# A change to a kernel

A Trainium2 kernel in raw Bass. Each change is traced through the code before it is run; then its result is given, and at the end why.

## The inputs

From the reference program:

~~~python
kernel_name = 'mk_rec_standalone_d1_rec_r8_21c91a'
~~~

The reference program's inputs, by name, type and shape:

~~~text
r_dense: float32 [512, 13]
r_sparse_idx: int32 [512, 26]
L0_rec_emb_tables: float32 [26, 12500, 64]
L0_rec_dw1: float32 [13, 64]
L0_rec_db1: float32 [64]
L0_rec_dw2: float32 [64, 64]
L0_rec_db2: float32 [64]
L0_rec_ow1: float32 [2079, 512]
L0_rec_ob1: float32 [512]
L0_rec_ow2: float32 [512, 256]
L0_rec_ob2: float32 [256]
L0_rec_ow3: float32 [256, 128]
L0_rec_ob3: float32 [128]
L0_rec_ow4: float32 [128, 1]
L0_rec_ob4: float32 [1]
~~~

## The kernel

This version passes the check below. Lines that stand in the diff are not repeated here, as marked.

~~~python
from contextlib import ExitStack
import concourse.bass as bass
from concourse import mybir
B = 512
NF = 26
V = 12500
D = 64
ND = 13
NE = NF + 1
H1, H2, H3 = 512, 256, 128
P = 128
TILES = B // P
LAST = TILES - 1
FIELD_CHUNKS = NF // 2
# ... lines 15 to 20 stand in the diff
DENSE_PLACE = SLOTS - 1
IDLE_PLACE = 2 * SLOTS - 1
# ... lines 23 to 39 stand in the diff
OW4 = OW3 + 2 * H3
OB2, OB3, OB4 = OW4 + 1, OW4 + 3, OW4 + 4
SMALL_COLS = OW4 + 5
F32 = mybir.dt.float32
I32 = mybir.dt.int32
ACT = mybir.ActivationFunctionType
ALU = mybir.AluOpType
def place(field):
    return EVEN_PLACE + field // 2 if field % 2 == 0 else ODD_PLACES[field // 2]
def build(nc, idx, tables, dense_pack, small_pack, w1, out):
    with ExitStack() as ctx:
        def sb(name, shape, dt=F32):
            return ctx.enter_context(nc.sbuf_tensor(name, shape, dt))
        def ps(name, shape):
            return ctx.enter_context(nc.psum_tensor(name, shape, F32))
        def sem(name):
            return ctx.enter_context(nc.semaphore(name))
        idx_raw = sb("idx_raw", [P, TILES, NF], I32)
        idx_wrap = sb("idx_wrap", [P, TILES, NF], I32)
# ... lines 59 to 73 stand in the diff
        y = sb("y", [1, B])
        ident = small[:, IDENT:IDENT + P]
        ow2 = small[:, OW2:OW2 + 4 * H2].rearrange("p (k n) -> p k n", k=4)
        ow3 = small[:, OW3:OW3 + 2 * H3].rearrange("p (k n) -> p k n", k=2)
# ... lines 78 to 85 stand in the diff
        idx_step = sem("idx_step")
        rows_ready = sem("rows_ready")
        rows_done = sem("rows_done")
        dense_in = sem("dense_in")
        small_in = sem("small_in")
# ... lines 91 to 104 stand in the diff
        acc_done = sem("acc_done")
        z1_done = sem("z1_done")
# ... lines 107 to 131 stand in the diff
            if g == 2:
                return bank.rearrange("p (h s b) -> p h s b", h=2, s=2)
            return bank.rearrange("p (c b) -> p c b", b=P)
# ... lines 135 to 151 stand in the diff
            sp.dma_start(idx_raw[:, 1:TILES, :], idx[:, 1:TILES, :]).then_inc(later_idx_in, 16)
# ... lines 153 to 163 stand in the diff
        def _(pool):
            nc.gpsimd.iota(table_base[:], pattern=[[0, TILES], [V, NF]], base=0,
                           channel_multiplier=0).then_inc(base_made, 1)
            pool.wait_ge(rows_ready, 1)
            for t in range(TILES):
                if t == 1:
# ... lines 170 to 183 stand in the diff
            nc.tensor.matmul(dense_mm1, dense_sb[0:ND, DENSE_W1:DENSE_W1 + D],
                             dense_sb[0:ND, DENSE_X:DENSE_X + B], start=True, stop=True).then_inc(dense_mm, 1)
            pe.wait_ge(dense_act, 1)
# ... lines 187 to 243 stand in the diff
                    pe.wait_ge(z1_done, t + step + 1)
# ... lines 245 to 311 stand in the diff
            act.dma_start(small[:], small_pack).then_inc(small_in, 16)
            act.wait_ge(dense_in, 16)
            act.wait_ge(dense_mm, 1)
# ... lines 315 to 370 stand in the diff
            def row_numbers(n, tiles, done):
                nc.vector.tensor_scalar(idx_wrap[:, tiles, :], idx_raw[:, tiles, :], 0, V, ALU.is_lt, ALU.mult) \
                  .then_inc(idx_step, 1)
                dve.wait_ge(idx_step, n + 1)
                nc.vector.scalar_tensor_tensor(idx_pos[:, tiles, :], idx_raw[:, tiles, :], -V,
                                               idx_wrap[:, tiles, :], ALU.max, ALU.add).then_inc(idx_step, 1)
                dve.wait_ge(idx_step, n + 2)
                dve.wait_ge(base_made, 1)
                nc.vector.scalar_tensor_tensor(rows[:, tiles, :], idx_pos[:, tiles, :], V - 1,
                                               table_base[:, tiles, :], ALU.min, ALU.add).then_inc(done, 1)
            row_numbers(0, slice(0, 1), rows_ready)
            dve.wait_ge(later_idx_in, 16)
# ... lines 383 to 432 stand in the diff
        return np.asarray(inputs[name])
    ow1 = given("L0_rec_ow1")
    w1 = np.zeros((P, CHUNKS, H1), ow1.dtype)
    fields = ow1[D:NE * D].reshape(FIELD_CHUNKS, P, H1)
    w1[:, 0:FIELD_CHUNKS] = fields.transpose(1, 0, 2)
    places = [DENSE_PLACE, *(place(s) for s in range(NF))]
    for g in range(1, NE):
# ... lines 440 to 448 stand in the diff
    dense_pack[:, DENSE_W2:DENSE_W2 + D] = given("L0_rec_dw2")
    dense_pack[:, DENSE_B1] = given("L0_rec_db1")
    dense_pack[:, DENSE_B2] = given("L0_rec_db2")
    small = np.zeros((P, SMALL_COLS), ow1.dtype)
    small[:, IDENT:IDENT + P] = np.eye(P, dtype=ow1.dtype)
    small[:, OW2:OW2 + 4 * H2] = given("L0_rec_ow2").reshape(4, P, H2).transpose(1, 0, 2).reshape(P, -1)
    small[:, OW3:OW3 + 2 * H3] = given("L0_rec_ow3").reshape(2, P, H3).transpose(1, 0, 2).reshape(P, -1)
    small[:, OW4:OW4 + 1] = given("L0_rec_ow4")
    small[:, OB2:OB2 + 2] = given("L0_rec_ob2").reshape(2, P).T
    small[:, OB3] = given("L0_rec_ob3")
    small[0, OB4] = given("L0_rec_ob4")[0]
    idx = given("r_sparse_idx").reshape(TILES, P, NF).transpose(1, 0, 2)
    return {
        "idx": np.ascontiguousarray(idx),
        "tables": given("L0_rec_emb_tables").reshape(NF * V, D),
        "dense_pack": dense_pack,
        "small_pack": small,
        "w1": w1,
    }
def kernel(**inputs):
    import concourse.bacc as bacc
    from concourse.bass_utils import run_bass_kernel_spmd
    nc = bacc.Bacc("TRN2", target_bir_lowering=False, num_devices=1)
    arrays = lay_out(inputs)
    args = [nc.dram_tensor(name, a.shape, mybir.dt.from_np(a.dtype), kind="ExternalInput").ap()
            for name, a in arrays.items()]
    out = nc.dram_tensor("out", (1, B), F32, kind="ExternalOutput").ap()
    build(nc, *args, out)
    got = run_bass_kernel_spmd(nc, [arrays], core_ids=[0])
    return got.results[0]["out"].reshape(B, 1)
~~~

## The check

Each version is built for the chip and then run in the instruction-level simulator with its race detector on. The run must end, and the outputs must be finite and agree with the reference within bounds. A version can fail by a data race, a semaphore race, a deadlock, NaN or inf, wrong values, a read of memory that it has not written, or a refusal by the build. The simulator fills memory that was never written with NaN and refuses most reads of bytes that still belong to an earlier tile.

## Change 1, to the kernel above

~~~diff
--- before.py
+++ after.py
@@ -15,6 +15,8 @@
 QUAD = 32
 GROUPS = [(0, 4), (4, 8), (8, 12), (12, 13)]
 NG = len(GROUPS)
+COLUMN_TILES = [0, 2]
+MATRIX_TILES = [1, 3]
 SLOTS = 7
 QUAD_SLOTS = [6, 6, 7, 7]
 PLACES = 4 * SLOTS
@@ -23,17 +25,37 @@
 EVEN_PLACE = 2 * SLOTS
 ODD_PLACES = [0, 1, 2, 3, 7, 8, 9, 10, 4, 5, 11, 12, 27]
 ONES_ROW = PLACES
-CHUNKS = FIELD_CHUNKS + SLOTS
+GROUP = P // 4
+HALF = GROUP // 2
+WHOLE_CHUNKS = 7
+def pair_steps():
+    steps, column = [], 0
+    for c in range(FIELD_CHUNKS):
+        for g, n in ([(2 * c, 2)] if c < WHOLE_CHUNKS else [(2 * c, 1), (2 * c + 1, 1)]):
+            steps.append((c, g, n, g + n, column))
+            column += n * (g + n)
+    return steps, column
+STEPS, COLUMNS = pair_steps()
+STEPS_UP_TO = [sum(1 for step in STEPS if step[0] <= c) for c in range(FIELD_CHUNKS)]
+PARTS = 3
+PART = (COLUMNS + PARTS - 1) // PARTS
+PRODUCT = max(n * rows for _, _, n, rows, _ in STEPS)
+PRODUCTS = 3
+SLOT_CHUNK = FIELD_CHUNKS
+COLUMN_CHUNK = SLOT_CHUNK + SLOTS
+CONST_CHUNK = COLUMN_CHUNK + PARTS
+CHUNKS = CONST_CHUNK + 1
 W_GROUP = 4
 W_GROUPS = CHUNKS // W_GROUP
-GROUP = P // 4
-HALF = GROUP // 2
-EARLY = LAST * P
-ECHOES = 3
-LAG = 2
+PACE = 192
+HELD_TILE = 2
+HOLDS = [7, 10]
+UNPACED_FROM = 18
 Z1_STEPS = [(0, 1), (1, 2), (2, 4)]
 K1 = H1 // P
 LAYER2_STEPS = [[(0, 0)], [(0, 1), (1, 0), (1, 1)], [(0, 2), (0, 3), (1, 2), (1, 3)]]
+ALL_OF_LAYER2 = [[(m, k) for m in range(2) for k in range(K1)]]
+PART_SAMPLES = [slice(0, 2 * P), slice(2 * P, 3 * P), slice(3 * P, 4 * P)]
 DENSE_X, DENSE_W1, DENSE_W2, DENSE_B1, DENSE_B2 = 0, B, B + D, B + 2 * D, B + 2 * D + 1
 DENSE_COLS = B + 2 * D + 2
 IDENT, OW2, OW3 = 0, P, P + 4 * H2
@@ -59,15 +81,20 @@
         idx_pos = sb("idx_pos", [P, TILES, NF], I32)
         table_base = sb("table_base", [P, TILES, NF], I32)
         rows = sb("rows", [P, TILES, NF], I32)
-        gathered = sb("gathered", [P, TILES, NF, D])
+        gathered = sb("gathered", [P, TILES, NE, D])
+        pace = sb("pace", [P, TILES * NF, PACE], mybir.dt.uint8)
         dense_sb = sb("dense_sb", [D, DENSE_COLS])
         small = sb("small", [P, SMALL_COLS])
         dense_h = sb("dense_h", [D, B])
-        dense_emb = sb("dense_emb", [D, B])
+        dense_emb = sb("dense_emb", [D + 1, B])
         w = sb("w", [P, CHUNKS, H1])
-        emb = sb("emb", [P, B, PLACES])
-        pairs = sb("pairs", [P, TILES, SLOTS, P])
-        z1 = sb("z1", [P, TILES, H1])
+        features = sb("features", [P, len(COLUMN_TILES), FIELD_CHUNKS, P])
+        product = sb("product", [P, PRODUCTS, PRODUCT, D])
+        columns = sb("columns", [P, len(COLUMN_TILES), COLUMNS])
+        columns_t = sb("columns_t", [PART, len(COLUMN_TILES), PARTS, P])
+        emb = sb("emb", [P, len(MATRIX_TILES) * P, PLACES])
+        pairs = sb("pairs", [P, len(MATRIX_TILES), SLOTS, P])
+        z1 = sb("z1", [P, 2, H1])
         z1t = sb("z1t", [P, K1, B])
         z2t = sb("z2t", [P, H2 // P, B])
         z3t = sb("z3t", [P, B])
@@ -78,8 +105,10 @@
         ow4 = small[:, OW4:OW4 + 1]
         turned = [ps(f"turned{i}", [P, 512]) for i in range(2)]
         inter = [ps(f"inter{i}", [P, 512]) for i in range(2)]
-        acc = [ps(f"acc{t}", [P, H1]) for t in range(TILES)]
+        acc = [ps(f"acc{i}", [P, H1]) for i in range(2)]
+        current = [ps(f"current{i}", [P, 512]) for i in range(2)]
         dense_mm1, dense_mm2 = inter[0][0:D, :], inter[1][0:D, :]
+        dense_turned = current[0][:, 0:len(COLUMN_TILES) * D]
         idx_in = sem("idx_in")
         later_idx_in = sem("later_idx_in")
         base_made = sem("base_made")
@@ -91,14 +120,22 @@
         w_in = [sem(f"w_in{i}") for i in range(W_GROUPS)]
         dense_mm = sem("dense_mm")
         dense_act = sem("dense_act")
+        dense_turn = sem("dense_turn")
+        dense_rows = sem("dense_rows")
         ones_set = sem("ones_set")
-        group_in = [[sem(f"group_in{t}_{g}") for g in range(NG)] for t in range(TILES)]
-        gathers_issued = sem("gathers_issued")
-        echo = sem("echo")
+        chunk_in = {t: [sem(f"chunk_in{t}_{c}") for c in range(FIELD_CHUNKS)] for t in COLUMN_TILES}
+        group_in = {t: [sem(f"group_in{t}_{g}") for g in range(NG)] for t in MATRIX_TILES}
+        gathers_held = sem("gathers_held")
         group_turned = sem("group_turned")
         kept_act = sem("kept_act")
         kept_dve = sem("kept_dve")
         dense_placed = sem("dense_placed")
+        current_set = sem("current_set")
+        multiplied = sem("multiplied")
+        summed = sem("summed")
+        columns_turn = sem("columns_turn")
+        columns_act = sem("columns_act")
+        columns_dve = sem("columns_dve")
         inter_done = sem("inter_done")
         moved_act = sem("moved_act")
         moved_dve = sem("moved_dve")
@@ -107,25 +144,30 @@
         z1_turn = sem("z1_turn")
         z1t_done = sem("z1t_done")
         z2_mm = sem("z2_mm")
-        z2_act = sem("z2_act")
-        z2_dve = sem("z2_dve")
+        z2_first = sem("z2_first")
+        z2_second = sem("z2_second")
         z3_mm = sem("z3_mm")
-        z3_act = sem("z3_act")
+        z3_done = sem("z3_done")
         y_mm = sem("y_mm")
         y_done = sem("y_done")
         y_out = sem("y_out")
         block = ctx.enter_context(nc.Block())
         def tile_of(t):
             return slice(t * P, (t + 1) * P)
+        def emb_tile(t):
+            i = MATRIX_TILES.index(t)
+            return slice(i * P, (i + 1) * P)
         def evens(t, g):
             c0, c1 = GROUPS[g]
-            return emb[:, tile_of(t), EVEN_PLACE + c0:EVEN_PLACE + c1].rearrange("p b c -> p c b")
+            if t in COLUMN_TILES:
+                return features[:, COLUMN_TILES.index(t), c0:c1, :]
+            return emb[:, emb_tile(t), EVEN_PLACE + c0:EVEN_PLACE + c1].rearrange("p b c -> p c b")
         def odds(t, g):
             c0, c1 = GROUPS[g]
             if g == 2:
-                return emb[0:D, tile_of(t), 0:2 * SLOTS].rearrange("p b (h s) -> p h s b", s=SLOTS)[:, :, 4:6, :]
+                return emb[0:D, emb_tile(t), 0:2 * SLOTS].rearrange("p b (h s) -> p h s b", s=SLOTS)[:, :, 4:6, :]
             first = ODD_PLACES[c0]
-            return emb[0:D, tile_of(t), first:first + c1 - c0].rearrange("p b c -> p c b")
+            return emb[0:D, emb_tile(t), first:first + c1 - c0].rearrange("p b c -> p c b")
         def turned_odds(g):
             c0, c1 = GROUPS[g]
             bank = turned[g % 2][D:P, 0:(c1 - c0) * P]
@@ -135,17 +177,30 @@
         def turned_all(g):
             c0, c1 = GROUPS[g]
             return turned[g % 2][:, 0:(c1 - c0) * P].rearrange("p (c b) -> p c b", b=P)
+        def two_rows(t, c):
+            return gathered[:, t, 1 + 2 * c:3 + 2 * c, :].rearrange("p f d -> p (f d)")
         def move(copy, t, k, quads):
+            i = MATRIX_TILES.index(t)
             for j in quads:
                 first = j * GROUP + k * HALF
                 for q in range(4):
                     top = QUAD_SLOTS[q]
                     src = inter[k][QUAD * j:QUAD * j + PLACES, 0:HALF * PLACES] \
                         .rearrange("p (n g) -> p g n", g=PLACES)[:, SLOTS * q:SLOTS * q + top, :]
-                    last = copy(pairs[QUAD * q:QUAD * q + PLACES, t, 0:top, first:first + HALF], src)
+                    last = copy(pairs[QUAD * q:QUAD * q + PLACES, i, 0:top, first:first + HALF], src)
             return last
+        def column_part(k):
+            return slice(k * PART, min((k + 1) * PART, COLUMNS))
+        def columns_turned(k):
+            part = column_part(k)
+            return inter[0][0:part.stop - part.start, k * P:(k + 1) * P]
         def z1_bank(t, step):
-            return (inter[0], inter[1], turned[0])[step] if t == LAST else acc[t]
+            return (inter[0], inter[1], turned[0])[step] if t == LAST else acc[t % 2]
+        z2_banks = [[inter[1][:, 0:2 * P], inter[1][:, 2 * P:4 * P]],
+                    [acc[0][:, 0:P], acc[0][:, P:2 * P]],
+                    [current[0][:, 0:P], current[1][:, 0:P]]]
+        z3_banks = [inter[1][:, 0:2 * P], acc[0][:, 2 * P:3 * P], turned[1][:, 0:P]]
+        y_banks = [inter[1][0:1, 2 * P:4 * P], acc[0][0:1, 3 * P:4 * P], inter[0][0:1, 0:P]]
         @block.sync
         def _(sp):
             sp.dma_start(idx_raw[:, 0:1, :], idx[:, 0:1, :]).then_inc(idx_in, 16)
@@ -153,11 +208,7 @@
             for g in range(W_GROUPS):
                 groups = slice(g * W_GROUP, (g + 1) * W_GROUP)
                 sp.dma_start(w[:, groups, :], w1[:, groups, :]).then_inc(w_in[g], 16)
-            for n in range(TILES * NF - LAG):
-                sp.wait_ge(gathers_issued, n + 1)
-                for _ in range(ECHOES):
-                    sp.sem_inc(echo, 1)
-            sp.wait_ge(y_done, 2)
+            sp.wait_ge(y_done, 3)
             sp.dma_start(out, y[:]).then_inc(y_out, 16)
             sp.wait_ge(y_out, 16)
         @block.gpsimd
@@ -170,14 +221,17 @@
                     pool.wait_ge(rows_done, 1)
                 for g, (c0, c1) in enumerate(GROUPS):
                     for s in range(2 * c0, 2 * c1):
-                        n = t * NF + s
-                        if n >= LAG:
-                            pool.wait_ge(echo, ECHOES * (n - LAG + 1))
+                        held = t == HELD_TILE and s in HOLDS
+                        landed = chunk_in[t][s // 2] if t in COLUMN_TILES else group_in[t][g]
                         pool.indirect_dma_start(
-                            out=gathered[:, t, s, :], out_offset=None, in_=tables,
+                            out=gathered[:, t, 1 + s, :], out_offset=None, in_=tables,
                             in_offset=bass.IndirectOffsetOnAxis(ap=rows[:, t, s:s + 1], axis=0),
-                            engine_sem=gathers_issued,
-                        ).then_inc(group_in[t][g], 16)
+                            engine_sem=gathers_held if held else None,
+                        ).then_inc(landed, 16)
+                        if held:
+                            pool.wait_ge(inter_done, HOLDS.index(s) + 1)
+                        elif t < LAST or s < UNPACED_FROM:
+                            nc.gpsimd.memset(pace[:, t * NF + s, :], 0)
         @block.tensor
         def _(pe):
             pe.wait_ge(dense_in, 16)
@@ -187,57 +241,96 @@
             nc.tensor.matmul(dense_mm2, dense_sb[:, DENSE_W2:DENSE_W2 + D],
                              dense_h[:], start=True, stop=True).then_inc(dense_mm, 1)
             pe.wait_ge(small_in, 16)
+            pe.wait_ge(dense_act, 2)
+            for i, t in enumerate(COLUMN_TILES):
+                mm = nc.tensor.transpose(dense_turned[:, i * D:(i + 1) * D], dense_emb[0:D, tile_of(t)],
+                                         ident[0:D, 0:D])
+            mm.then_inc(dense_turn, 1)
             def turn(t, g):
                 c0, c1 = GROUPS[g]
-                pe.wait_ge(group_in[t][g], 2 * (c1 - c0) * 16)
+                if t in COLUMN_TILES:
+                    for c in range(c0, c1):
+                        pe.wait_ge(chunk_in[t][c], 2 * 16)
+                else:
+                    pe.wait_ge(group_in[t][g], 2 * (c1 - c0) * 16)
                 if g >= 2:
                     kept(t, g - 2)
                 elif t:
                     kept(t - 1, g + 2)
                 for c in range(c0, c1):
-                    mm = nc.tensor.transpose(turned[g % 2][:, (c - c0) * P:(c - c0 + 1) * P],
-                                             gathered[:, t, 2 * c:2 * c + 2, :].rearrange("p f d -> p (f d)"), ident)
+                    mm = nc.tensor.transpose(turned[g % 2][:, (c - c0) * P:(c - c0 + 1) * P], two_rows(t, c), ident)
                 if t == LAST and g == NG - 1:
-                    moved(t - 1)
-                    mm = nc.tensor.transpose(inter[0][:, 0:P],
-                                             gathered[:, t, 2 * c0:2 * c0 + 2, :].rearrange("p f d -> p (f d)"), ident)
+                    pe.wait_ge(columns_dve, 1)
+                    mm = nc.tensor.transpose(inter[0][:, 0:P], two_rows(t, c0), ident)
                 mm.then_inc(group_turned, 1)
             def kept(t, g):
-                pe.wait_ge(kept_dve if g % 2 else kept_act, t * 2 + g // 2 + 1)
+                pe.wait_ge(kept_act, t * NG + g + 1)
                 if t == LAST and g == NG - 1:
-                    pe.wait_ge(kept_act, t * 2 + 3)
+                    pe.wait_ge(kept_dve, 1)
             def field_products(t, g, chunks=None):
                 if t == 0:
                     pe.wait_ge(w_in[g], 16)
                 kept(t, g)
                 for c in range(*(chunks or GROUPS[g])):
-                    nc.tensor.matmul(acc[t][:], emb[:, tile_of(t), place(2 * c)], w[:, c, :],
-                                     start=(c == 0), stop=False)
+                    stationary = features[:, COLUMN_TILES.index(t), c, :] if t in COLUMN_TILES \
+                        else emb[:, emb_tile(t), place(2 * c)]
+                    nc.tensor.matmul(acc[t % 2][:], stationary, w[:, c, :], start=(c == 0), stop=False)
+            def dense_product(t):
+                if t == 0:
+                    pe.wait_ge(ones_set, 3)
+                    pe.wait_ge(w_in[CONST_CHUNK // W_GROUP], 16)
+                nc.tensor.matmul(acc[t % 2][:], dense_emb[:, tile_of(t)], w[0:D + 1, CONST_CHUNK, :],
+                                 start=False, stop=False)
             def interactions(t, k):
                 if k == 0:
-                    if t == 0:
-                        pe.wait_ge(dense_placed, 1)
-                    kept(t, 2)
+                    pe.wait_ge(dense_placed, 1)
                     kept(t, 3)
-                    if t:
-                        moved(t - 1)
+                    if t == 1:
+                        pe.wait_ge(columns_act, 1)
+                    else:
+                        pe.wait_ge(columns_dve, 1)
+                if t == LAST and k == 1:
+                    pe.wait_ge(y_done, 1)
+                if t < LAST:
+                    pe.wait_ge(gathers_held, k + 1)
                 for n in range(HALF):
                     for j in range(4):
-                        b = t * P + j * GROUP + k * HALF + n
+                        b = emb_tile(t).start + j * GROUP + k * HALF + n
                         mm = nc.tensor.matmul(inter[k][QUAD * j:QUAD * j + PLACES, n * PLACES:(n + 1) * PLACES],
                                               emb[0:D, b, :], emb[0:D, b, :], start=True, stop=True)
                 mm.then_inc(inter_done, 1)
-            def moved(t):
-                pe.wait_ge(moved_act, t + 1)
-                pe.wait_ge(moved_dve, t + 1)
             def pair_product(t):
+                if t == 1:
+                    for g in range(SLOT_CHUNK // W_GROUP, (COLUMN_CHUNK - 1) // W_GROUP + 1):
+                        pe.wait_ge(w_in[g], 16)
+                pe.wait_ge(moved_act, MATRIX_TILES.index(t) + 1)
+                if t == LAST:
+                    pe.wait_ge(moved_dve, 1)
+                for s in range(SLOTS):
+                    mm = nc.tensor.matmul(acc[t % 2][:], pairs[:, MATRIX_TILES.index(t), s, :], w[:, SLOT_CHUNK + s, :],
+                                          start=False, stop=(s == SLOTS - 1))
+                mm.then_inc(acc_done, 1)
+            def columns_to_rows(t):
+                i = COLUMN_TILES.index(t)
+                pe.wait_ge(summed, (i + 1) * len(STEPS))
+                if t > 1:
+                    pe.wait_ge(moved_act, 1)
+                for k in range(PARTS):
+                    mm = nc.tensor.transpose(columns_turned(k), columns[:, i, column_part(k)], ident)
+                mm.then_inc(columns_turn, 1)
+            def column_product(t):
+                i = COLUMN_TILES.index(t)
                 if t == 0:
-                    pe.wait_ge(w_in[W_GROUPS - 2], 16)
-                    pe.wait_ge(w_in[W_GROUPS - 1], 16)
-                moved(t)
-                for s in range(SLOTS):
-                    mm = nc.tensor.matmul(acc[t][:], pairs[:, t, s, :], w[:, FIELD_CHUNKS + s, :],
-                                          start=False, stop=(s == SLOTS - 1))
+                    pe.wait_ge(w_in[COLUMN_CHUNK // W_GROUP], 16)
+                    pe.wait_ge(w_in[(CONST_CHUNK - 1) // W_GROUP], 16)
+                    pe.wait_ge(columns_act, 1)
+                else:
+                    pe.wait_ge(columns_dve, 1)
+                for k in range(PARTS):
+                    part = column_part(k)
+                    size = part.stop - part.start
+                    mm = nc.tensor.matmul(acc[t % 2][:], columns_t[0:size, i, k, :], w[0:size, COLUMN_CHUNK + k, :],
+                                          start=False, stop=(k == PARTS - 1))
                 mm.then_inc(acc_done, 1)
             def z1_to_features(t, steps):
                 for step, (k0, k1) in enumerate(steps):
@@ -245,67 +338,80 @@
                     bank = z1_bank(t, step)
                     for k in range(k0, k1):
                         mm = nc.tensor.transpose(bank[:, k * P:(k + 1) * P],
-                                                 z1[:, t, k * P:(k + 1) * P], ident)
+                                                 z1[:, t % 2, k * P:(k + 1) * P], ident)
                     mm.then_inc(z1_turn, 1)
-            def layer2(samples, done, steps, banks):
-                n = samples.stop - samples.start
+            def layer2(part, done, steps, banks):
+                samples = PART_SAMPLES[part]
                 for step, products in enumerate(steps):
                     pe.wait_ge(z1t_done, done + step + 1)
                     for m, k in products:
-                        mm = nc.tensor.matmul(banks[m][:, 0:n], ow2[:, k, m * P:(m + 1) * P],
+                        mm = nc.tensor.matmul(banks[m], ow2[:, k, m * P:(m + 1) * P],
                                               z1t[:, k, samples], start=(k == 0), stop=(k == K1 - 1))
                         if k == K1 - 1:
                             mm.then_inc(z2_mm, 1)
-            def layer3(samples, part, bank):
-                n = samples.stop - samples.start
-                pe.wait_ge(z2_act, part + 1)
-                nc.tensor.matmul(bank[:, 0:n], ow3[:, 0, :], z2t[:, 0, samples], start=True, stop=False)
-                pe.wait_ge(z2_dve, part + 1)
-                nc.tensor.matmul(bank[:, 0:n], ow3[:, 1, :], z2t[:, 1, samples], start=False, stop=True) \
-                  .then_inc(z3_mm, 1)
-            def layer4(samples, part, bank):
-                n = samples.stop - samples.start
-                pe.wait_ge(z3_act, part + 1)
-                nc.tensor.matmul(bank[0:1, 0:n], ow4, z3t[:, samples], start=True, stop=True).then_inc(y_mm, 1)
-            early, late = slice(0, EARLY), slice(EARLY, B)
+            def layer3(part, bank):
+                samples = PART_SAMPLES[part]
+                pe.wait_ge(z2_first, part + 1)
+                if part < 2:
+                    pe.wait_ge(z2_second, part + 1)
+                nc.tensor.matmul(bank, ow3[:, 0, :], z2t[:, 0, samples], start=True, stop=False)
+                pe.wait_ge(z2_second, part + 1)
+                nc.tensor.matmul(bank, ow3[:, 1, :], z2t[:, 1, samples], start=False, stop=True).then_inc(z3_mm, 1)
+            def layer4(part, bank):
+                pe.wait_ge(z3_done, part + 1)
+                nc.tensor.matmul(bank, ow4, z3t[:, PART_SAMPLES[part]], start=True, stop=True).then_inc(y_mm, 1)
             at_once = [(0, K1)]
-            for t in range(TILES):
-                if t:
-                    interactions(t - 1, 0)
-                turn(t, 0)
-                if t:
-                    interactions(t - 1, 1)
-                field_products(t, 0)
-                if t:
-                    pair_product(t - 1)
-                    z1_to_features(t - 1, at_once)
-                turn(t, 1)
-                if t < LAST:
-                    field_products(t, 1)
-                    turn(t, 2)
-                    field_products(t, 2)
-                    turn(t, 3)
-                    field_products(t, 3)
-            layer2(early, LAST - 1, [[(m, k) for m in range(2) for k in range(K1)]], (acc[0], acc[1]))
-            c0, c1 = GROUPS[1]
-            field_products(LAST, 1, (c0, c0 + 1))
-            layer3(early, 0, acc[2])
-            field_products(LAST, 1, (c0 + 1, c0 + 3))
-            turn(LAST, 2)
-            layer4(early, 0, acc[0])
-            field_products(LAST, 1, (c0 + 3, c1))
-            turn(LAST, 3)
+            for g in range(NG):
+                turn(0, g)
+                field_products(0, g)
+            dense_product(0)
+            for g in range(2):
+                turn(1, g)
+                field_products(1, g)
+            turn(1, 2)
+            columns_to_rows(0)
+            field_products(1, 2)
+            column_product(0)
+            turn(1, 3)
+            z1_to_features(0, at_once)
+            field_products(1, 3)
+            interactions(1, 0)
+            turn(2, 0)
+            interactions(1, 1)
+            pe.wait_ge(z1t_done, 1)
+            field_products(2, 0)
+            pair_product(1)
+            z1_to_features(1, at_once)
+            for g in range(1, NG):
+                turn(2, g)
+                field_products(2, g)
+            dense_product(2)
+            turn(3, 0)
+            layer2(0, 1, ALL_OF_LAYER2, z2_banks[0])
+            field_products(3, 0)
+            layer3(0, z3_banks[0])
+            columns_to_rows(2)
+            turn(3, 1)
+            column_product(2)
+            layer4(0, y_banks[0])
+            field_products(3, 1)
+            z1_to_features(2, at_once)
+            turn(3, 2)
+            layer2(1, 2, ALL_OF_LAYER2, z2_banks[1])
+            turn(3, 3)
             c0, c1 = GROUPS[2]
-            interactions(LAST, 0)
-            field_products(LAST, 2, (c0, c0 + 2))
-            interactions(LAST, 1)
-            field_products(LAST, 2, (c0 + 2, c1))
-            field_products(LAST, 3)
-            pair_product(LAST)
+            interactions(3, 0)
+            field_products(3, 2, (c0, c0 + 2))
+            layer3(1, z3_banks[1])
+            interactions(3, 1)
+            field_products(3, 2, (c0 + 2, c1))
+            layer4(1, y_banks[1])
+            field_products(3, 3)
+            pair_product(3)
             z1_to_features(LAST, Z1_STEPS)
-            layer2(late, LAST, LAYER2_STEPS, (acc[1], acc[2]))
-            layer3(late, 1, turned[1])
-            layer4(late, 1, inter[0])
+            layer2(2, LAST, LAYER2_STEPS, z2_banks[2])
+            layer3(2, z3_banks[2])
+            layer4(2, y_banks[2])
         @block.scalar
         def _(act):
             act.dma_start(dense_sb[:], dense_pack).then_inc(dense_in, 16)
@@ -315,56 +421,85 @@
             nc.scalar.activation(dense_h[:], dense_mm1, ACT.Relu,
                                  bias=dense_sb[:, DENSE_B1:DENSE_B1 + 1]).then_inc(dense_act, 1)
             act.wait_ge(dense_mm, 2)
-            nc.scalar.activation(dense_emb[:], dense_mm2, ACT.Relu,
+            nc.scalar.activation(dense_emb[0:D, :], dense_mm2, ACT.Relu,
                                  bias=dense_sb[:, DENSE_B2:DENSE_B2 + 1]).then_inc(dense_act, 1)
             act.wait_ge(small_in, 16)
+            act.wait_ge(dense_turn, 1)
+            nc.scalar.activation(gathered[:, 0:LAST:2, 0, :], dense_turned.rearrange("p (t d) -> p t d", d=D),
+                                 ACT.Copy).then_inc(dense_rows, 1)
             def keep(t, g):
                 act.wait_ge(group_turned, t * NG + g + 1)
-                nc.scalar.activation(evens(t, g), turned_all(g), ACT.Copy)
-                nc.scalar.activation(odds(t, g), turned_odds(g), ACT.Copy).then_inc(kept_act, 1)
-            def moves(t, k):
-                act.wait_ge(inter_done, t * 2 + k + 1)
-                last = move(lambda dst, src: nc.scalar.activation(dst, src, ACT.Copy), t, k, (0, 1))
+                last = nc.scalar.activation(evens(t, g), turned_all(g), ACT.Copy)
+                if t in MATRIX_TILES:
+                    last = nc.scalar.activation(odds(t, g), turned_odds(g), ACT.Copy)
+                last.then_inc(kept_act, 1)
+            def keep_columns(t):
+                act.wait_ge(columns_turn, 1)
+                for k in range(PARTS):
+                    size = column_part(k).stop - column_part(k).start
+                    last = nc.scalar.activation(columns_t[0:size, 0, k, :], columns_turned(k), ACT.Copy)
+                last.then_inc(columns_act, 1)
+            def moves(t, k, quads):
+                act.wait_ge(inter_done, MATRIX_TILES.index(t) * 2 + k + 1)
+                last = move(lambda dst, src: nc.scalar.activation(dst, src, ACT.Copy), t, k, quads)
                 if k == 1:
                     last.then_inc(moved_act, 1)
             def z1_relu(t, steps):
                 act.wait_ge(acc_done, t + 1)
+                if t == LAST:
+                    act.wait_ge(z1_turn, 2)
                 for k0, k1 in steps:
-                    nc.scalar.activation(z1[:, t, k0 * P:k1 * P], acc[t][:, k0 * P:k1 * P], ACT.Relu).then_inc(z1_done, 1)
-            def z2_relu(samples, part, bank):
-                act.wait_ge(z2_mm, part * 2 + 1)
-                nc.scalar.activation(z2t[:, 0, samples], bank[:, 0:samples.stop - samples.start], ACT.Relu,
-                                     bias=small[:, OB2:OB2 + 1]).then_inc(z2_act, 1)
-            def z3_relu(samples, part, bank):
+                    nc.scalar.activation(z1[:, t % 2, k0 * P:k1 * P], acc[t % 2][:, k0 * P:k1 * P], ACT.Relu) \
+                      .then_inc(z1_done, 1)
+            def z1_features(t):
+                act.wait_ge(z1_turn, t + 1)
+                nc.scalar.activation(z1t[:, :, tile_of(t)], z1_bank(t, 0)[:].rearrange("p (k b) -> p k b", b=P),
+                                     ACT.Copy).then_inc(z1t_done, 1)
+            def z2_relu(part, m):
+                act.wait_ge(z2_mm, part * 2 + (m + 1 if part == 2 else 2))
+                nc.scalar.activation(z2t[:, m, PART_SAMPLES[part]], z2_banks[part][m], ACT.Relu,
+                                     bias=small[:, OB2 + m:OB2 + m + 1]).then_inc(z2_second if m else z2_first, 1)
+            def z3_relu(part):
                 act.wait_ge(z3_mm, part + 1)
-                nc.scalar.activation(z3t[:, samples], bank[:, 0:samples.stop - samples.start], ACT.Relu,
-                                     bias=small[:, OB3:OB3 + 1]).then_inc(z3_act, 1)
+                nc.scalar.activation(z3t[:, PART_SAMPLES[part]], z3_banks[part], ACT.Relu,
+                                     bias=small[:, OB3:OB3 + 1]).then_inc(z3_done, 1)
             act.wait_ge(ones_set, 2)
             act.wait_ge(dense_act, 2)
-            nc.scalar.activation(emb[0:D, :, DENSE_PLACE], dense_emb[:], ACT.Copy)
-            nc.scalar.activation(pairs[0:D, :, SLOTS - 1, :], dense_emb[:].rearrange("p (t b) -> p t b", b=P),
+            nc.scalar.activation(emb[0:D, :, DENSE_PLACE].rearrange("p (t b) -> p t b", b=P),
+                                 dense_emb[0:D, :].rearrange("p (i t b) -> p i t b", t=2, b=P)[:, :, 1, :], ACT.Copy)
+            nc.scalar.activation(pairs[0:D, :, SLOTS - 1, :],
+                                 dense_emb[0:D, :].rearrange("p (i t b) -> p i t b", t=2, b=P)[:, :, 1, :],
                                  ACT.Copy).then_inc(dense_placed, 1)
-            early, late = slice(0, EARLY), slice(EARLY, B)
             at_once = [(0, K1)]
-            for t in range(TILES):
-                if t:
-                    moves(t - 1, 0)
-                keep(t, 0)
-                if t:
-                    moves(t - 1, 1)
-                    z1_relu(t - 1, at_once)
-                if t == LAST:
-                    z2_relu(early, 0, acc[0])
-                    z3_relu(early, 0, acc[2])
-                keep(t, 2)
+            for g in range(NG):
+                keep(0, g)
+            for g in range(3):
+                keep(1, g)
+            keep_columns(0)
+            z1_relu(0, at_once)
+            keep(1, 3)
+            z1_features(0)
+            moves(1, 0, range(4))
+            keep(2, 0)
+            moves(1, 1, range(4))
+            z1_relu(1, at_once)
+            z1_features(1)
+            for g in range(1, NG):
+                keep(2, g)
+            z2_relu(0, 0)
+            z2_relu(0, 1)
+            keep(3, 0)
+            z3_relu(0)
+            keep(3, 1)
+            keep(3, 2)
             act.wait_ge(group_turned, TILES * NG)
             nc.scalar.activation(odds(LAST, NG - 1), inter[0][D:P, 0:P].rearrange("p (c b) -> p c b", b=P), ACT.Copy) \
               .then_inc(kept_act, 1)
-            moves(LAST, 0)
-            moves(LAST, 1)
+            moves(3, 0, (0, 1))
+            moves(3, 1, (0, 1))
             z1_relu(LAST, Z1_STEPS)
-            z2_relu(late, 1, acc[1])
-            z3_relu(late, 1, turned[1])
+            z2_relu(2, 0)
+            z3_relu(2)
         @block.vector
         def _(dve):
             dve.wait_ge(idx_in, 16)
@@ -383,50 +518,94 @@
             row_numbers(2, slice(1, TILES), rows_done)
             nc.vector.memset(pairs[:], 1.0).then_inc(ones_set, 1)
             nc.vector.memset(emb[:, :, IDLE_PLACE], 0.0).then_inc(ones_set, 1)
+            nc.vector.memset(dense_emb[D:D + 1, :], 1.0).then_inc(ones_set, 1)
             dve.wait_ge(small_in, 16)
-            def keep(t, g):
-                dve.wait_ge(group_turned, t * NG + g + 1)
-                nc.vector.tensor_copy(evens(t, g), turned_all(g))
-                nc.vector.tensor_copy(odds(t, g), turned_odds(g)).then_inc(kept_dve, 1)
+            def pair_columns(t):
+                i = COLUMN_TILES.index(t)
+                dve.wait_ge(dense_rows, 1)
+                for n, (c, g, fields, rows_before, column) in enumerate(STEPS):
+                    number = i * len(STEPS) + n
+                    bank = current[c % 2]
+                    if n == 0 or STEPS[n - 1][0] < c:
+                        dve.wait_ge(chunk_in[t][c], 2 * 16)
+                        if c >= 2:
+                            dve.wait_ge(multiplied, i * len(STEPS) + STEPS_UP_TO[c - 2])
+                        elif i:
+                            dve.wait_ge(multiplied, i * len(STEPS))
+                        nc.vector.tensor_copy(bank[:, 0:2 * D], two_rows(t, c)).then_inc(current_set, 1)
+                    if n:
+                        pair_sums(t, n - 1)
+                    if number >= PRODUCTS:
+                        dve.wait_ge(summed, number - PRODUCTS + 1)
+                    dve.wait_ge(current_set, i * FIELD_CHUNKS + c + 1)
+                    first = g - 2 * c
+                    shape = [P, fields, rows_before, D]
+                    nc.vector.tensor_tensor(
+                        product[:, number % PRODUCTS, 0:fields * rows_before, :].rearrange("p (g f) d -> p g f d", g=fields),
+                        gathered[:, t, 0:rows_before, :].unsqueeze(1).broadcast_to(shape),
+                        bank[:, first * D:(first + fields) * D].rearrange("p (g d) -> p g d", d=D)
+                        .unsqueeze(2).broadcast_to(shape),
+                        ALU.mult).then_inc(multiplied, 1)
+                pair_sums(t, len(STEPS) - 1)
+            def pair_sums(t, n):
+                i = COLUMN_TILES.index(t)
+                number = i * len(STEPS) + n
+                _, _, fields, rows_before, column = STEPS[n]
+                size = fields * rows_before
+                dve.wait_ge(multiplied, number + 1)
+                nc.vector.tensor_reduce(columns[:, i, column:column + size], product[:, number % PRODUCTS, 0:size, :],
+                                        mybir.AxisListType.X, ALU.add).then_inc(summed, 1)
+            def keep_columns(t):
+                dve.wait_ge(columns_turn, 2)
+                for k in range(PARTS):
+                    size = column_part(k).stop - column_part(k).start
+                    last = nc.vector.tensor_copy(columns_t[0:size, 1, k, :], columns_turned(k))
+                last.then_inc(columns_dve, 1)
             def moves(t, k):
-                dve.wait_ge(inter_done, t * 2 + k + 1)
+                dve.wait_ge(inter_done, MATRIX_TILES.index(t) * 2 + k + 1)
                 last = move(nc.vector.tensor_copy, t, k, (2, 3))
                 if k == 1:
                     last.then_inc(moved_dve, 1)
+            def z1_relu(t):
+                dve.wait_ge(acc_done, t + 1)
+                nc.vector.tensor_scalar(z1[:, t % 2, :], acc[t % 2][:], 0.0, None, ALU.max).then_inc(z1_done, 1)
             def z1_features(t, steps):
                 for step, (k0, k1) in enumerate(steps):
                     dve.wait_ge(z1_turn, t + step + 1)
                     nc.vector.tensor_copy(z1t[:, k0:k1, tile_of(t)],
                                           z1_bank(t, step)[:, k0 * P:k1 * P].rearrange("p (k b) -> p k b", b=P)) \
                       .then_inc(z1t_done, 1)
-            def z2_relu(samples, part, bank):
-                dve.wait_ge(z2_mm, part * 2 + 2)
-                nc.vector.tensor_scalar(z2t[:, 1, samples], bank[:, 0:samples.stop - samples.start],
-                                        small[:, OB2 + 1:OB2 + 2], 0.0, ALU.add, ALU.max).then_inc(z2_dve, 1)
-            def outputs(samples, part, bank):
+            def z2_relu(part, m):
+                dve.wait_ge(z2_mm, part * 2 + (m + 1 if part == 2 else 2))
+                nc.vector.tensor_scalar(z2t[:, m, PART_SAMPLES[part]], z2_banks[part][m],
+                                        small[:, OB2 + m:OB2 + m + 1], 0.0, ALU.add, ALU.max) \
+                  .then_inc(z2_second if m else z2_first, 1)
+            def z3_relu(part):
+                dve.wait_ge(z3_mm, part + 1)
+                nc.vector.tensor_scalar(z3t[:, PART_SAMPLES[part]], z3_banks[part],
+                                        small[:, OB3:OB3 + 1], 0.0, ALU.add, ALU.max).then_inc(z3_done, 1)
+            def outputs(part):
                 dve.wait_ge(y_mm, part + 1)
-                nc.vector.tensor_scalar(y[:, samples], bank[0:1, 0:samples.stop - samples.start],
-                                        small[0:1, OB4:OB4 + 1], None, ALU.add).then_inc(y_done, 1)
-            early, late = slice(0, EARLY), slice(EARLY, B)
+                nc.vector.tensor_scalar(y[:, PART_SAMPLES[part]], y_banks[part], small[0:1, OB4:OB4 + 1], None,
+                                        ALU.add).then_inc(y_done, 1)
             at_once = [(0, K1)]
-            for t in range(TILES):
-                if t:
-                    moves(t - 1, 0)
-                    moves(t - 1, 1)
-                    z1_features(t - 1, at_once)
-                keep(t, 1)
-                if t == LAST:
-                    z2_relu(early, 0, acc[1])
-                    outputs(early, 0, acc[0])
-                if t < LAST:
-                    keep(t, 3)
+            for t in COLUMN_TILES:
+                pair_columns(t)
+            keep_columns(2)
+            z1_relu(2)
+            outputs(0)
+            z1_features(2, at_once)
+            z2_relu(1, 0)
+            z2_relu(1, 1)
             dve.wait_ge(group_turned, TILES * NG)
             nc.vector.tensor_copy(evens(LAST, NG - 1), turned_all(NG - 1)).then_inc(kept_dve, 1)
-            moves(LAST, 0)
-            moves(LAST, 1)
+            z3_relu(1)
+            moves(3, 0)
+            outputs(1)
+            moves(3, 1)
             z1_features(LAST, Z1_STEPS)
-            z2_relu(late, 1, acc[2])
-            outputs(late, 1, inter[0])
+            z2_relu(2, 1)
+            outputs(2)
 def lay_out(inputs):
     import numpy as np
     def given(name):
@@ -440,9 +619,17 @@
         q, slot = divmod(places[g], SLOTS)
         for f in range(g):
             pair = NE * D + f * NE - f * (f + 1) // 2 + g - f - 1
-            w1[QUAD * q + places[f], FIELD_CHUNKS + slot] = ow1[pair]
-    w1[0:D, CHUNKS - 1] = ow1[0:D]
-    w1[ONES_ROW, FIELD_CHUNKS] = given("L0_rec_ob1")
+            w1[QUAD * q + places[f], SLOT_CHUNK + slot] = ow1[pair]
+    w1[0:D, SLOT_CHUNK + SLOTS - 1] = ow1[0:D]
+    w1[ONES_ROW, SLOT_CHUNK] = given("L0_rec_ob1")
+    for _, first, n, rows, column in STEPS:
+        for i in range(n):
+            for f in range(first + i + 1):
+                pair = NE * D + f * NE - f * (f + 1) // 2 + first + i - f
+                part, row = divmod(column + i * rows + f, PART)
+                w1[row, COLUMN_CHUNK + part] = ow1[pair]
+    w1[0:D, CONST_CHUNK] = ow1[0:D]
+    w1[D, CONST_CHUNK] = given("L0_rec_ob1")
     dense_pack = np.zeros((D, DENSE_COLS), ow1.dtype)
     dense_pack[0:ND, DENSE_X:DENSE_X + B] = given("r_dense").T
     dense_pack[0:ND, DENSE_W1:DENSE_W1 + D] = given("L0_rec_dw1")
~~~

### Trace

1. The hunks in order.
 - Constants: tiles 0 and 2 are column tiles, tiles 1 and 3 matrix tiles. `STEPS`, `PARTS`, `PRODUCTS` and new chunk indices of `w` appear.
 - SBUF: `gathered` gains row 0, `dense_emb` row D. `pace`, `features`, `product`, `columns` and `columns_t` are new; `emb`, `pairs` and `z1` shrink.
 - PSUM: four `acc` become two, plus two `current`.
 - Semaphores: `chunk_in`, `gathers_held`, `dense_turn`, `dense_rows`, `multiplied`, `summed`, `columns_*`, `z2_first/second` and `z3_done` come in; `echo` goes.
 - Helpers: bank lists for layers 2 to 4.
 - Sync and pool: the echo loop goes; memsets and two holds replace it.
 - PE, ACT and DVE are reordered; `lay_out` fills chunks 20 to 23.

2. Sizes. `COLUMNS` is 112 for c=0..6 (4c+4 each) plus 246 for c=7..12 (4c+3 each), so 358. `PART` = 120, the last part 118, `len(STEPS)` = 7+12 = 19, `PRODUCT` = 28, `CHUNKS` = 24 and `W_GROUPS` = 6. SBUF bytes per partition:
 - gathered 27648, pace 19968, w 49152, emb 28672: 125440.
 - pairs 7168, z1 4096, z1t 8192, z2t 4096, z3t 2048, y 2048: 153088.
 - five index tensors 2080, dense_sb 2568, small 5652, dense_h and dense_emb 4096: 167484.
 - features 13312, product 21504, columns 2864, columns_t 3072: 208236.
 The Trainium skill's SBUF page gives about 208 KiB usable. It fits by about 4,600. PSUM has exactly 8 banks.

3. Pair indexing. Is the self pair harmful? For c=0, `rows`=2, both fields multiply gathered rows 0 and 1. Field 1 with row 1 is its own square. `lay_out` writes weights only for `f in range(first + i + 1)`, hence f=0 for i=0, leaving that weight zero. For field index first+i+1 the formula gives `first + i - f`, the old g-f-1. The last step (12, 25, 1, 26) uses `first`=1 and rows 0..25, ending at 357 = part 2, row 117, below 118. Values agree.

4. Gathered row 0. ACT writes `gathered[:, 0:LAST:2, 0, :]`, t=0 and 2, after `dense_turn` 1. DVE waits `dense_rows` 1, which also frees `current[0]`. Field rows come from `gathered[:, t, 1 + s, :]`; each chunk waits 2*16, the full count of its two DMAs. Rows 0..2c+1 are therefore all landed.

5. DVE loop. At c=2 the bank copy waits `multiplied` 2, `STEPS_UP_TO[0]`=1 being needed at least: the code asks 1, which is step 0, the only reader of that copy. At c=8 it asks `STEPS_UP_TO[6]`=7, covering both-field step 6. For t=2, c=0 and 1 ask 19. `current_set` 13i+c+1 guards each read. Product slot 3 of step 3 waits `summed` 1, and step 19 waits 17; sums were issued earlier, so no wait points forward. Correction to the first sentence: the c=2 wait value is 1, not 2. Only one `tensor_tensor` input is PSUM, which the skill's PSUM page permits.

6. Columns to rows. `summed` 19 precedes the transposes into `inter[0]`, 3*128 columns; dense output there was released by `dense_act` 1. ACT raises `columns_act`, which gates both `column_product(0)` and `interactions(1, 0)`. For tile 2, `summed` 38 precedes the transposes and `moved_act` 1 frees the same bank; `columns_dve` gates the later transposes and interactions.

7. Does the pool hold cycle with PE? PE asks `gathers_held` 1 before interactions(1,0); pool issues t=2, s=7 without needing PE first, then waits `inter_done` 1. `turn(2, 0)` needs s=0..7, and s=7 is already issued. `gathers_held` 2 needs s=10, issued after `inter_done` 1; then `inter_done` 2 frees the pool. DVE's tile 2 columns only come later. No cycle.

8. Reuse of `acc`. Tile 0: z1 transposes into `acc[0]` after `z1_done` 1; ACT copies them and PE waits `z1t_done` 1 before `field_products(2, 0)`. Tile 1: `layer2(0, 1, ...)` waits `z1t_done` 2 before `field_products(3, 0)`. Tile 2 reuses z1 slot 0 after `acc_done` 3, behind the slot's transposes in PE order; the skill's tensor page states MATMULs complete in program order. Tile 3 asks `z1_turn` 2.

9. Head banks.
 - Part 0 uses `inter[1]` after `moved_act` 1; layer3 waits both relus before overwriting it, layer4 waits `z3_done` 1, and `interactions(3, 1)` waits `y_done` 1.
 - Part 1 uses `acc[0]` after `z1t_done` 3, with the same pattern; nothing else touches that bank afterwards.
 - Part 2 uses `current[0]` and `current[1]`, whose DVE users ended before `summed` 38, then `turned[1]` and `inter[0]`, freed by kept(3,3) and `z1t_done`.
 Groups sharing one bank run one after another, so a later start cannot clear an open sum.

10. Semaphores raised by two engines. `z2_first` is ACT 1, DVE 2, ACT 3. DVE's relu needs `z2_mm` 4, issued after PE has seen value 1. `z3_done` is ordered through layer4 in the same way. `z1_done` runs ACT 1, 2, DVE 3, ACT 4..6; `z1t_done` runs ACT 1, 2, DVE 3..6. Each step follows a PE wait on the previous value.

11. Tail order. ACT: z2_relu(0), keep(3,0), z3_relu(0), keep(3,1), keep(3,2) matches PE's layer2(0), field_products(3,0), layer3(0), turn(3,1). DVE: keep_columns, z1_relu(2), outputs(0), z1_features(2), z2_relu(1) precedes `group_turned` 16; PE needs exactly these before turn(3,3). `kept_act` ends at 16, `kept_dve` at 1. For tile 3 ACT moves quads 0 and 1, DVE 2 and 3: different 32-partition quadrants, which the skill's PSUM page states do not collide. The final odds read `inter[0]` while evens read `turned[1]`. Sync asks `y_done` 3, and three outputs cover 512 samples.

12. Unwritten bytes. `dense_emb` row 64 is memset and `ones_set` 3 awaited. Features are fully kept before use; `columns_t` is read only to `size`. `emb` above partition 63 is read only at even places, written by all-partition copies. `w` groups 3 to 5 are awaited before chunks 13 to 23. `pace` is only written.

13. Forecast: no fault stands. The riskiest access is reuse of `inter[1]` by interactions(3,1) after part 0's output, closed by `pe.wait_ge(y_done, 1)`. Remaining doubt lies in the SBUF margin of about 4,600 bytes. The version should pass.

Verdict before the run: it passes the check (chance of passing: 88 in 100).

### Result

The version passed the check.

## Why change 1 passed

A near version failed with a data race:

~~~text
PsumBankConflict: PSUM bank conflict (core 0): Activation READ(inter1) and the earlier PE WRITE(inter1) both use PSUM bank 3, partitions 0-31, and nothing orders them: the earlier instruction is PE instruction #245 and engine Activation is only synchronized with PE instructions through #241.
Prior Instruction I-802 :  PE Matmult out=[dt.float32@inter1_set+256:[[512, 128], [1, 256]]] in=[dt.float32@z1t_set+1536:[[2048, 128], [1, 256]], dt.float32@small_set+1024:[[1413, 128], [1, 128]]] start_tensor_calc=False stop_tensor_calc=True tile_size=(128, 128) tile_position=(0, 0)  update:S[z2_mm]++1
[cut]
~~~

From that version to this one:

~~~diff
--- before.py
+++ after.py
@@ -353,4 +353,6 @@
                 samples = PART_SAMPLES[part]
                 pe.wait_ge(z2_first, part + 1)
+                if part < 2:
+                    pe.wait_ge(z2_second, part + 1)
                 nc.tensor.matmul(bank, ow3[:, 0, :], z2t[:, 0, samples], start=True, stop=False)
                 pe.wait_ge(z2_second, part + 1)
@@ -455,5 +457,5 @@
                                      ACT.Copy).then_inc(z1t_done, 1)
             def z2_relu(part, m):
-                act.wait_ge(z2_mm, part * 2 + m + 1)
+                act.wait_ge(z2_mm, part * 2 + (m + 1 if part == 2 else 2))
                 nc.scalar.activation(z2t[:, m, PART_SAMPLES[part]], z2_banks[part][m], ACT.Relu,
                                      bias=small[:, OB2 + m:OB2 + m + 1]).then_inc(z2_second if m else z2_first, 1)
@@ -575,5 +577,5 @@
                       .then_inc(z1t_done, 1)
             def z2_relu(part, m):
-                dve.wait_ge(z2_mm, part * 2 + m + 1)
+                dve.wait_ge(z2_mm, part * 2 + (m + 1 if part == 2 else 2))
                 nc.vector.tensor_scalar(z2t[:, m, PART_SAMPLES[part]], z2_banks[part][m],
                                         small[:, OB2 + m:OB2 + m + 1], 0.0, ALU.add, ALU.max) \
~~~

Parts 0 and 1 each put both layer 2 halves in one PSUM bank. `z2_banks[0]` splits `inter[1]` at column `2 * P`; `z2_banks[1]` splits `acc[0]`. The easiest break is a relu that reads half 0 while PE still accumulates half 1.

`z2_relu` closes this by waiting for `part * 2 + (m + 1 if part == 2 else 2)`: `z2_mm` 2 for part 0 and 4 for part 1, so both halves are finished. Part 2 keeps `m + 1` because its halves lie in `current[0]` and `current[1]`.

The near version waited for `part * 2 + m + 1`. For part 0, m=0 that is 1, reached at PE #241. The message names PE #245, four matmuls later, writing `inter1` at +256, which is half 1. The ACT reader is likely `z2_relu(0, 0)`. Columns differ, but the rule in both the message and the Trainium skill's PSUM page is bank and quadrant, not address.

The added `pe.wait_ge(z2_second, part + 1)` under `part < 2` guards the reverse side: `layer3` writes the same bank (for part 0 at half 0's columns, for part 1 at columns `2 * P` to `3 * P`) while the m=1 relu may still read half 1. That pair, and the `acc[0]` case on DVE, were not run separately. The skill page says such a collision raises an error and gives wrong data on trn2.

The trace in hindsight. The forecast was right. Step 9 came nearest: "layer3 waits both relus before overwriting it". It never tested the m=0 relu against PE's m=1 matmuls, though step 10 cites `z2_mm` 4.
False steps:
- Step 5: "Product slot 3 of step 3": 3 % 3 is slot 0. Its "waits `multiplied` 2" is 1, corrected there.
- Step 10: "Each step follows a PE wait on the previous value": `z1_done` 4, 5 and 6 come from consecutive ACT instructions with no PE wait between.
- Step 11: "PE needs exactly these before turn(3,3)": `z2_relu(1, ...)` is awaited only after `turn(3, 3)`.

The pass settles step 13's doubt about the build's SBUF space.

To carry over. When a change packs two matmul outputs into one PSUM bank and quadrant, check that each reader waits for the last PE write there that does not itself wait for the reader, and that each later PE write there waits for every reader, even at disjoint columns.
